# A change to a kernel

A Trainium2 kernel in raw Bass. Each change is traced through the code before it is run; then its result is given, and at the end why.

## The inputs

The reference program's inputs, by name, type and shape:

~~~text
x: float32 [16, 512, 256]
adj: int32 [16, 512, 512]
L0_gnn_attn_w: float32 [3, 512]
L0_gnn_attn_b: float32 [3]
L0_gnn_W1: float32 [3, 256, 1024]
L0_gnn_b1: float32 [3, 1024]
L0_gnn_W2: float32 [3, 1024, 256]
L0_gnn_b2: float32 [3, 256]
L0_gnn_g1: float32 [3, 256]
L0_gnn_beta1: float32 [3, 256]
L0_gnn_g2: float32 [3, 256]
L0_gnn_beta2: float32 [3, 256]
L1_gnn_W: float32 [256, 256]
L1_gnn_a: float32 [512, 1]
~~~

## The kernel

This version passes the check below. Parts that the changes do not touch are left out, as marked.

~~~python
from contextlib import ExitStack
import concourse.bass as bass
from concourse import mybir
F32 = mybir.dt.float32
F32R = mybir.dt.float32r
BF16 = mybir.dt.bfloat16
I32 = mybir.dt.int32
ALU = mybir.AluOpType
ACT = mybir.ActivationFunctionType
P = 128
EPS = 1e-5
SLOPE = 0.2
MASKED = -1e30
class Counted:
    def __init__(self, sem, per, unit):
        self.sem, self.per, self.unit = sem, per, unit
    def at(self, step, k=None):
        return step * (self.per * self.unit) + (self.per if k is None else k) * self.unit
def begun(value):
    return not isinstance(value, int) or value > 0
def gnn_program(nc, x, adj, attn_w, attn_b, W1, b1, W2, b2, g1, beta1, g2, beta2, Wl, al, out):
    B, N, D = x.shape
    LAYERS, _, F = W1.shape
    NC = N // P
    KC = D // P
    FC = F // P
    STEPS = 2 * LAYERS
    PAIRS = B // 2
    RING = 3
    LAST = LAYERS - 1
    BY_VECTOR = (1, 3, 4)
    BY_POOL = tuple(f for f in range(FC) if f not in BY_VECTOR)
    def lo_turn(f):
        return (1, BY_VECTOR.index(f) + 1) if f in BY_VECTOR else (0, BY_POOL.index(f) + 1)
    with ExitStack() as ctx:
        def sb(name, shape, dt):
            return ctx.enter_context(nc.sbuf_tensor(name, shape, dt))
        def sem(name, per=1, unit=1):
            return Counted(ctx.enter_context(nc.semaphore(name)), per, unit)
# ... lines 40 to 44 left out
        VECS = LAYERS * (FC + 2 * KC)
# ... lines 46 to 93 left out
        o_tmp = sb("o_tmp", [P, 2, D], F32)
# ... lines 95 to 111 left out
        def bank(name):
            return ctx.enter_context(nc.psum_tensor(name, [P, 512], F32))
        ps_u = [bank("ps_u0"), bank("ps_u1")]
        ps_d = [bank("ps_d0"), bank("ps_d1")]
        ps_a = [bank("ps_a0"), bank("ps_a1")]
        ps_t = [bank("ps_t0"), bank("ps_t1")]
        loaded = sem("loaded", 1, 16)
        weights_in = [sem(f"weights_in{i}", 1, 16) for i in range(2)]
# ... lines 120 to 133 left out
        mask_pe = sem("mask_pe", NC + 1)
        mask_ready = sem("mask_ready", NC + 1)
        s_ready = sem("s_ready")
        sj_bc = sem("sj_bc")
# ... lines 138 to 145 left out
        rsum_ready = sem("rsum_ready", NC)
        y_ready = sem("y_ready", NC)
        ln1_chain = sem("ln1_chain", 4)
        ln1_rstd = sem("ln1_rstd")
# ... lines 150 to 184 left out
        o_done = sem("o_done", NC)
        o_low = sem("o_low", NC)
        o_leaky = sem("o_leaky", NC)
        o_ready = sem("o_ready", NC)
        stored = [sem(f"stored{side}", NC, 16) for side in range(2)]
        block = ctx.enter_context(nc.Block())
# ... lines 191 to 195 left out
        SETUP = 4 + 4 * (LAYERS - 1) + 2 * KC
        SMALL = 10
        def staged(i):
            _, _, _, k, n = weight_loads[i]
            return stage[min(i, 1)][:, 0:k * n].rearrange("p (k n) -> p k n", k=k)
        def each_pair(engine, body):
            body(0, True, PAIRS == 1)
            if PAIRS > 2:
                with engine.Fori(1, PAIRS - 1) as pair:
                    body(pair, False, False)
            if PAIRS > 1:
                body(PAIRS - 1, False, True)
        def slots(pair, first, last):
            for layer in range(LAYERS):
                for side in range(2):
                    n = pair * STEPS + 2 * layer + side
                    final = None
                    if side == 1 and layer == LAST:
                        final = pair * 2
                    if side == 0 and layer == 0 and not first:
                        final = pair * 2 - 1
                    prepare = pair * 2 + 2 + side if layer == LAST and not last else None
                    attend = not (side == 1 and layer == LAST and last)
                    yield n, side, layer, final, prepare, attend, (layer + side) % LAYERS
        @block.sync
        def _(sp):
# ... lines 222 to 226 left out
                (w_last[:, :, 0:D], Wl.rearrange("(k p) f -> p k f", p=P)),
                (a_row, al.rearrange("(t d) o -> o t d", t=2).broadcast_to([P, 2, D])),
                (g2_row[:, :, :], g2.rearrange("(o l) d -> o l d", o=1).broadcast_to([P, LAYERS, D])),
                (beta2_row[:, :, :], beta2.rearrange("(o l) d -> o l d", o=1).broadcast_to([P, LAYERS, D])),
                (b2_two, b2.rearrange("(o l) d -> o l d", o=1).broadcast_to([2, LAYERS, D])),
                (bias_col[:, 0, :], attn_b.rearrange("(o l) -> o l", o=1).broadcast_to([P, LAYERS])),
            ]
            assert len(small) == SMALL
            def load_weights(i):
                if i >= 2:
                    sp.wait_ge(w_low.sem, w_low.at(i - 1))
                sp.dma_start(staged(i), weight_loads[i][0]).then_inc(weights_in[i % 2].sem, 16)
            def load_input(g, side, step_before):
                if step_before is not None:
                    sp.wait_ge(y_ready.sem, y_ready.at(step_before))
                sp.dma_start(x_nat[:, side, :, 0:D], x[g].rearrange("(c p) d -> p c d", p=P)).then_inc(x_loaded[side].sem, 16)
                load_adjacency(g, range(NC))
            def load_adjacency(g, chunks):
                for c in chunks:
                    if begun(self_added.at(g, c - 1)):
                        sp.wait_ge(self_added.sem, self_added.at(g, c - 1))
                    sp.dma_start(adj_in[:, c % 2, :], adj[g][c * P:(c + 1) * P, :]).then_inc(adj_loaded[c % 2].sem, 16)
            def load_residual(pair, side):
                g = pair * 2 + side
                if begun(stored[side].at(pair - 1)):
                    sp.wait_ge(stored[side].sem, stored[side].at(pair - 1))
                sp.dma_start(x_res[:, side, :, :], x[g].rearrange("(c p) d -> p c d", p=P)).then_inc(res_loaded[side].sem, 16)
            def store(g, side):
                for c in range(NC):
                    sp.wait_ge(o_ready.sem, o_ready.at(g, c + 1))
                    sp.dma_start(out[g][c * P:(c + 1) * P, :], x_res[:, side, c, :]).then_inc(stored[side].sem, 16)
            load_adjacency(0, (0, 1))
            sp.wait_ge(consts.sem, consts.at(0))
            sp.dma_start(x_nat[:, 0, :, 0:D], x[0].rearrange("(c p) d -> p c d", p=P)).then_inc(x_loaded[0].sem, 16)
            for dst, src in small:
                sp.dma_start(dst, src).then_inc(loaded.sem, 16)
            load_adjacency(0, (2, 3))
            load_weights(0)
            load_weights(1)
            load_input(1, 1, None)
            def pair_body(pair, first, last):
                for n, side, layer, final, prepare, attend, _ in slots(pair, first, last):
                    if layer == 0 and not first:
                        store(pair * 2 - 2 + side, side)
                    if first and n + 2 < len(weight_loads):
                        load_weights(n + 2)
                    if layer == LAST:
                        if first and side == 0:
                            sp.wait_ge(w_low.sem, w_low.at(len(weight_loads) - 1))
                        load_residual(pair, side)
                    if prepare is not None:
                        load_input(prepare, side, n)
            each_pair(sp, pair_body)
            for side in range(2):
                store(B - 2 + side, side)
            for side in range(2):
                sp.wait_ge(stored[side].sem, stored[side].at(PAIRS - 1))
        @block.tensor
        def _(pe):
            def columns_to_rows(dst, col):
                for c in range(NC):
                    last = pe.transpose(dst[:, c * P:(c + 1) * P], col[:, c:c + 1].broadcast_to([P, P]),
                                        ident[:, :])
                return last
            def mask_transposes(g, side, chunks):
                for c in chunks:
                    view = ps_t[c % 2][:, :].bitcast(BF16)
                    if c >= 2:
                        pe.wait_ge(mask_ready.sem, mask_ready.at(g, c - 1))
                    if c < NC:
                        pe.wait_ge(nat_ready.sem, nat_ready.at(g, c + 1))
                    for j in range(NC):
                        block = mask_nat[:, side, c, j * P:(j + 1) * P] if c < NC else diag_nat[:, j, :]
                        last = pe.transpose(view[:, j * P:(j + 1) * P], block, ident_b[:, :])
                    last.then_inc(mask_pe.sem, 1)
            def scores_row(n):
                pe.wait_ge(s_ready.sem, s_ready.at(n))
                columns_to_rows(ps_t[0], s_j).then_inc(sj_bc.sem, 1)
            def bound_rows(n):
                pe.wait_ge(row_chain.sem, row_chain.at(n))
                columns_to_rows(ps_t[0], low).then_inc(rows_bc.sem, 1)
                columns_to_rows(ps_t[1], high).then_inc(rows_bc.sem, 1)
            def attend_out(n, side, layer, g, late):
                if layer == 0:
                    pe.wait_ge(x0_ready.sem, x0_ready.at(g))
                else:
                    pe.wait_ge(x_ready.sem, x_ready.at(n - 2))
                for c in range(NC):
                    if c >= 2:
                        pe.wait_ge(y_ready.sem, y_ready.at(n, c - 1))
                    elif late is not None:
                        pe.wait_ge(o_leaky.sem, o_leaky.at(late, NC - 1 + c))
                    elif begun(y_ready.at(n - 1)):
                        pe.wait_ge(y_ready.sem, y_ready.at(n - 1))
                    for j in range(NC):
                        if c == 0:
                            pe.wait_ge(p_ready.sem, p_ready.at(n, j + 1))
                        last = pe.matmul(ps_a[c % 2][:, 0:D + 1], probs[:, j, c * P:(c + 1) * P], x_nat[:, side, j, :],
                                         start=(j == 0), stop=(j == NC - 1))
                    last.then_inc(agg_done.sem, 1)
            def turn_tokens(source, applied, turned, step):
                for c in range(NC):
                    pe.wait_ge(applied.sem, applied.at(step, c + 1))
                    for k in range(KC):
                        last = pe.transpose(ps_t[k][:, c * P:(c + 1) * P], source[:, c, k * P:(k + 1) * P], ident[:, :])
                        if c == NC - 1:
                            last.then_inc(turned.sem, 1)
            def up_first(n, layer):
# ... lines 335 to 342 left out
                for f in range(2):
# ... lines 344 to 348 left out
                    last.then_inc(u_done.sem, 1)
            def up(n, layer, f):
                pe.wait_ge(gelu_done.sem, gelu_done.at(n, f - 1))
                lhs = slice(f * P, (f + 1) * P)
                terms = [(w, h, k) for k in range(KC) for w, h in ((w1_hi, h_hi), (w1_hi, h_lo), (w1_lo, h_hi))]
                for i, (w, h, k) in enumerate(terms):
                    last = pe.matmul(ps_u[f % 2][:, :], w[:, layer, k, lhs], h[:, k, :],
                                     start=(i == 0), stop=(i == len(terms) - 1))
                last.then_inc(u_done.sem, 1)
            def residual(n, layer):
                for c in range(NC):
# ... lines 360 to 368 left out
                    pe.matmul(dst[:, cols:cols + D], ones_r[:, :], b2_parts[:, layer, :], start=False, stop=False,
                              skip_group_check=True)
            def down(n, layer, f):
                if f == 0:
                    residual(n, layer)
                by, turn = lo_turn(f)
                pe.wait_ge(lo_done[by].sem, lo_done[by].at(n, turn))
                r = f % RING
                for c in range(NC):
                    cols = (c % 2) * D
                    tok = slice(c * P, (c + 1) * P)
                    for i, (h, w) in enumerate(((gelu_hi, w2_hi), (gelu_hi, w2_lo), (gelu_lo, w2_hi))):
                        last = pe.matmul(ps_d[c // 2][:, cols:cols + D], h[:, r, tok], w[:, layer, f, :],
                                         start=False, stop=(f == FC - 1 and i == 2), skip_group_check=True)
                    if f == FC - 1 and c % 2 == 1:
                        last.then_inc(d_done.sem, 1)
                    if f < FC - 1 and c == NC - 1:
                        last.then_inc(d_used.sem, 1)
            def project(g, n):
                pe.wait_ge(g_act.sem, g_act.at(g))
                for c in range(NC):
                    if c >= 2:
                        pe.wait_ge(wh_copy.sem, wh_copy.at(g, c - 1))
                    else:
                        pe.wait_ge(y_ready.sem, y_ready.at(n, NC - 1 + c))
                    for k in range(KC):
                        last = pe.matmul(ps_a[c % 2][:, 0:D + 2], h_last[:, k, c * P:(c + 1) * P], w_last[:, k, :],
                                         start=(k == 0), stop=(k == KC - 1))
                    last.then_inc(wh_done.sem, 1)
            def final_rows(g):
                pe.wait_ge(wh_copy.sem, wh_copy.at(g))
                columns_to_rows(ps_a[1], wh[:, :, D]).then_inc(g_rows.sem, 1)
            def final_out(g, chunks):
                pe.wait_ge(wh_scaled.sem, wh_scaled.at(g))
                for c in chunks:
                    if c >= 2:
                        pe.wait_ge(o_leaky.sem, o_leaky.at(g, c - 1))
                    for j in range(NC):
                        last = pe.matmul(ps_a[c % 2][:, 0:D], probs[:, j, c * P:(c + 1) * P], wh[:, j, 0:D],
                                         start=(j == 0), stop=(j == NC - 1))
                    last.then_inc(o_done.sem, 1)
            pe.wait_ge(consts.sem, consts.at(2))
            mask_transposes(0, 0, range(NC + 1))
            pe.wait_ge(mask_ready.sem, mask_ready.at(0, NC + 1))
            scores_row(0)
            bound_rows(0)
            pe.wait_ge(loaded.sem, loaded.at(SMALL - 1))
            pe.transpose(ps_u[0][:, 0:VECS], vec_rows, ident[0:VECS, 0:VECS]).then_inc(vec_tr.sem, 1)
            attend_out(0, 0, 0, 0, None)
            mask_transposes(1, 1, range(NC + 1))
            pe.wait_ge(mask_ready.sem, mask_ready.at(1, NC + 1))
            turn_tokens(normed, ln1_apply, h_tr, 0)
            pe.wait_ge(setup_v.sem, setup_v.at(SETUP - 1))
            def regular_slot(n, side, layer, late, prepare, graph_a, layer_a):
                up_first(n, layer)
                up(n, layer, 2)
                up(n, layer, 3)
                down(n, layer, 0)
                pe.wait_ge(h_act.sem, h_act.at(n))
                if late is None:
                    scores_row(n + 1)
                down(n, layer, 1)
                up(n, layer, 4)
                if late is not None:
                    scores_row(n + 1)
                    final_out(late, range(NC))
                down(n, layer, 2)
                bound_rows(n + 1)
                up(n, layer, 5)
                down(n, layer, 3)
                up(n, layer, 6)
                attend_out(n + 1, 1 - side, layer_a, graph_a, late)
                pe.wait_ge(q_ready.sem, q_ready.at(n + 1))
                if prepare is not None:
                    mask_transposes(prepare, 0, (0, 1))
                down(n, layer, 4)
                if prepare is not None:
                    mask_transposes(prepare, 0, (2, 3))
                up(n, layer, 7)
                if prepare is not None:
                    mask_transposes(prepare, 0, (4,))
                down(n, layer, 5)
                if prepare is not None:
                    pe.wait_ge(mask_ready.sem, mask_ready.at(prepare, NC + 1))
                turn_tokens(normed, ln1_apply, h_tr, n + 1)
                down(n, layer, 6)
                down(n, layer, 7)
            def final_slot(n, side, layer, final, late, attend, graph_a, layer_a):
                up_first(n, layer)
                pe.wait_ge(h_act.sem, h_act.at(n))
                up(n, layer, 2)
                up(n, layer, 3)
                if late is not None:
                    mask_transposes(graph_a, 1, (0, 1))
                down(n, layer, 0)
                down(n, layer, 1)
                if late is not None:
                    mask_transposes(graph_a, 1, (2, 3))
                up(n, layer, 4)
                if late is not None:
                    final_out(late, (0, 1))
                    mask_transposes(graph_a, 1, (4,))
                down(n, layer, 2)
                if late is not None:
                    final_out(late, (2, 3))
                    pe.wait_ge(mask_ready.sem, mask_ready.at(graph_a, NC + 1))
                    scores_row(n + 1)
                if attend and late is None:
                    scores_row(n + 1)
                up(n, layer, 5)
                down(n, layer, 3)
                if attend:
                    bound_rows(n + 1)
                up(n, layer, 6)
                down(n, layer, 4)
                up(n, layer, 7)
                if attend:
                    attend_out(n + 1, 1 - side, layer_a, graph_a, late)
                turn_tokens(wh, lng_apply, g_tr, final)
                down(n, layer, 5)
                project(final, n + 1 if attend else n)
                final_rows(final)
                if attend:
                    turn_tokens(normed, ln1_apply, h_tr, n + 1)
                down(n, layer, 6)
                down(n, layer, 7)
            def pair_body(pair, first, last):
                for n, side, layer, final, prepare, attend, layer_a in slots(pair, first, last):
                    graph_a = pair * 2 + 1 if side == 0 else pair * 2 + 2
                    late = pair * 2 - 2 + side if layer == 0 and not first else None
                    if first and side == 0:
                        pe.wait_ge(w_high.sem, w_high.at(2 * layer + 1))
                        pe.wait_ge(w_low.sem, w_low.at(2 * layer + 1))
                    if final is None:
                        regular_slot(n, side, layer, late, prepare if side == 0 else None, graph_a, layer_a)
                    else:
                        final_slot(n, side, layer, final, late, attend, graph_a, layer_a)
            each_pair(pe, pair_body)
            final_out(B - 2, range(NC))
            turn_tokens(wh, lng_apply, g_tr, B - 1)
            pe.wait_ge(o_leaky.sem, o_leaky.at(B - 2))
            project(B - 1, B * LAYERS - 1)
            final_rows(B - 1)
            final_out(B - 1, range(NC))
        @block.scalar
        def _(act):
            def mask_copies(g, side, chunks):
                if begun(mask_g_ready.at(g - 2)):
                    act.wait_ge(mask_g_ready.sem, mask_g_ready.at(g - 2))
                for c in chunks:
                    act.wait_ge(mask_pe.sem, mask_pe.at(g, c + 1))
                    src = ps_t[c % 2][:, :].bitcast(BF16)[:, 0:N].rearrange("p (j i) -> p j i", i=P)
                    dst = mask_t[:, side, :, c * P:(c + 1) * P] if c < NC else diag_t[:, side, :, :]
                    act.activation(dst, src, ACT.Copy).then_inc(mask_ready.sem, 1)
            def input_apply(g, side):
                act.wait_ge(ln0_shift.sem, ln0_shift.at(g))
                for c in range(NC):
                    last = act.activation(x_nat[:, side, c, 0:D], x_nat[:, side, c, 0:D], ACT.Relu,
                                          bias=x0_shift[:, c:c + 1], scale=rstd[:, c:c + 1])
                last.then_inc(x0_ready.sem, 1)
            def low_row(n):
                act.wait_ge(rows_bc.sem, rows_bc.at(n, 1))
                act.activation(low_sb[:, :], ps_t[0][:, :], ACT.Copy).then_inc(low_ready.sem, 1)
            def exps(n):
                for j in range(NC):
                    act.wait_ge(q_masked[j % 2].sem, q_masked[j % 2].at(n, j // 2 + 1))
                    act.activation(probs[:, j, :], probs[:, j, :], ACT.Exp, bias=s_j2[:, j:j + 1]).then_inc(p_ready.sem, 1)
            def h_split(n, layer):
                for k in range(KC):
                    act.wait_ge(h_tr.sem, h_tr.at(n, k + 1))
                    act.activation(h_hi[:, k, :], ps_t[k][:, :], ACT.Identity,
                                   bias=beta1_col[:, layer, k:k + 1], scale=g1_col[:, layer, k:k + 1]).then_inc(hi_ready.sem, 1)
                    act.activation(h_full[:, k, :], ps_t[k][:, :], ACT.Identity, bias=beta1_col[:, layer, k:k + 1],
                                   scale=g1_col[:, layer, k:k + 1]).then_inc(h_act.sem, 1)
            def gelu(n, layer, f):
                act.wait_ge(u_done.sem, u_done.at(n, f + 1))
                by, turn = lo_turn((f - 2) % FC)
                step = n if f >= 2 else n - 1
                if begun(lo_done[by].at(step, turn)):
                    act.wait_ge(lo_done[by].sem, lo_done[by].at(step, turn))
                full = act.activation(g_full[:, f % 2, :], ps_u[f % 2][:, :], ACT.Gelu, bias=b1_col[:, layer, f:f + 1])
                if f == 0:
                    full.then_inc(gelu_done.sem, 1)
                    return
                if f >= RING:
                    act.wait_ge(d_used.sem, d_used.at(n, f - RING + 1))
                act.activation(gelu_hi[:, f % RING, :], ps_u[f % 2][:, :], ACT.Gelu,
                               bias=b1_col[:, layer, f:f + 1]).then_inc(gelu_done.sem, 1)
            def final_h(g):
                for k in range(KC):
                    act.wait_ge(g_tr.sem, g_tr.at(g, k + 1))
                    act.activation(h_last[:, k, :], ps_t[k][:, :], ACT.Relu).then_inc(g_act.sem, 1)
            def final_wh(g):
                for c in range(NC):
                    act.wait_ge(wh_done.sem, wh_done.at(g, c + 1))
                    act.activation(wh[:, c, :], ps_a[c % 2][:, 0:D + 2], ACT.Copy).then_inc(wh_copy.sem, 1)
            def final_low(g):
                act.wait_ge(g_rows.sem, g_rows.at(g))
                act.activation(low_sb[:, :], ps_a[1][:, :], ACT.Copy, scale=SLOPE).then_inc(g_low.sem, 1)
            def final_exps(g):
                for j in range(NC):
                    act.wait_ge(g_neg.sem, g_neg.at(g, j + 1))
                    act.activation(probs[:, j, :], probs[:, j, :], ACT.Exp, bias=col_neg[:, j:j + 1],
                                   accum_out=col_sum[:, j:j + 1]).then_inc(g_exp.sem, 1)
            def high_part(i):
                act.wait_ge(weights_in[i % 2].sem, weights_in[i % 2].at(i // 2))
                act.activation(weight_loads[i][1], staged(i), ACT.Copy).then_inc(w_high.sem, 1)
            mask_copies(0, 0, range(NC + 1))
            input_apply(0, 0)
            high_part(0)
# ... lines 579 to 582 left out
            exps(0)
            mask_copies(1, 1, range(NC + 1))
            act.wait_ge(vec_ready.sem, vec_ready.at(0))
            h_split(0, 0)
            def pair_body(pair, first, last):
                for n, side, layer, final, prepare, attend, layer_a in slots(pair, first, last):
                    late = pair * 2 - 2 + side if layer == 0 and not first else None
                    masks_y = pair * 2 + 1 if side == 0 and late is not None else None
                    masks_x = prepare if side == 0 else None
                    gelu(n, layer, 0)
                    gelu(n, layer, 1)
                    gelu(n, layer, 2)
                    if late is not None:
                        final_exps(late)
                    if masks_y is not None:
                        mask_copies(masks_y, 1, (0, 1))
                    if masks_y is not None:
                        mask_copies(masks_y, 1, (2, 3))
                    if attend and layer_a == 0:
                        input_apply(pair * 2 + 1 + side, 1 - side)
                    gelu(n, layer, 3)
                    if first and n + 2 < len(weight_loads):
                        high_part(n + 2)
                    gelu(n, layer, 4)
                    if masks_y is not None:
                        mask_copies(masks_y, 1, (4,))
                    if final is not None:
                        gelu(n, layer, 5)
                    if attend:
                        low_row(n + 1)
                        exps(n + 1)
                    if final is None:
                        gelu(n, layer, 5)
                    gelu(n, layer, 6)
                    if final is not None:
                        final_h(final)
                    if masks_x is not None:
                        mask_copies(masks_x, 0, (0, 1))
                    if masks_x is not None:
                        mask_copies(masks_x, 0, (2, 3))
                    gelu(n, layer, 7)
                    if final is not None:
                        final_wh(final)
                        final_low(final)
                    if masks_x is not None:
                        mask_copies(masks_x, 0, (4,))
                    if attend:
                        h_split(n + 1, layer_a)
            each_pair(act, pair_body)
            final_exps(B - 2)
            final_h(B - 1)
            final_wh(B - 1)
            final_low(B - 1)
            final_exps(B - 1)
        @block.vector
        def _(dve):
            def norm_stats(source, chain, idx):
                for c in range(NC):
                    last = dve.bn_stats(stats[:, c, :], source(c))
                last.then_inc(chain.sem, 1)
                variance(chain, idx)
            def variance(chain, idx):
                dve.wait_ge(chain.sem, chain.at(idx, 1))
                dve.tensor_tensor(mean_sum[:, :], stats[:, :, 1], stats[:, :, 4], ALU.add)
                dve.tensor_tensor(mean_gap[:, :], stats[:, :, 1], stats[:, :, 4], ALU.subtract)
                dve.scalar_tensor_tensor(out=squares[:, :], in0=stats[:, :, 2], scalar=D * EPS,
                                         in1=stats[:, :, 5], op0=ALU.add, op1=ALU.add).then_inc(chain.sem, 1)
                dve.wait_ge(chain.sem, chain.at(idx, 2))
                dve.tensor_scalar(mean[:, :], mean_sum[:, :], 0.5, None, ALU.mult)
                dve.scalar_tensor_tensor(out=gap_sq[:, :], in0=mean_gap[:, :], scalar=0.25,
                                         in1=mean_gap[:, :], op0=ALU.mult, op1=ALU.mult).then_inc(chain.sem, 1)
                dve.wait_ge(chain.sem, chain.at(idx, 3))
                dve.scalar_tensor_tensor(out=var_eps[:, :], in0=squares[:, :], scalar=1.0 / D,
                                         in1=gap_sq[:, :], op0=ALU.mult, op1=ALU.add).then_inc(chain.sem, 1)
            def prepare_masks(g, side, chunks):
                for c in chunks:
                    blk = slice(c * P, (c + 1) * P)
                    dve.wait_ge(adj_loaded[c % 2].sem, adj_loaded[c % 2].at(g, c // 2 + 1))
                    dve.tensor_scalar(mask_nat[:, side, c, :], adj_in[:, c % 2, :], 0.0, MASKED, ALU.is_le, ALU.mult)
                    dve.tensor_scalar(diag_nat[:, c, :], adj_in[:, c % 2, blk], 0.0, MASKED, ALU.is_le, ALU.mult)
                    dve.tensor_tensor(adj_self[:, :], adj_in[:, c % 2, blk], ident[:, :], ALU.add).then_inc(self_added.sem, 1)
                    dve.wait_ge(self_added.sem, self_added.at(g, c + 1))
                    dve.tensor_scalar(mask_nat[:, side, c, blk], adj_self[:, :], 0.0, MASKED,
                                      ALU.is_le, ALU.mult).then_inc(nat_ready.sem, 1)
                    dve.wait_ge(nat_ready.sem, nat_ready.at(g, c + 1))
            def prepare_x(g, side, pair, meanwhile=None, late=None):
                dve.wait_ge(x_loaded[side].sem, x_loaded[side].at(pair))
                norm_stats(lambda c: x_nat[:, side, c, 0:D], ln0_chain, g)
                if meanwhile is not None:
                    gelu_rest(meanwhile, 1)
                if late is not None:
                    final_scale(late)
                dve.wait_ge(ln0_rstd.sem, ln0_rstd.at(g))
                dve.scalar_tensor_tensor(out=x0_shift[:, :], in0=mean[:, :], scalar=-1.0, in1=rstd[:, :],
                                         op0=ALU.mult, op1=ALU.mult).then_inc(ln0_shift.sem, 1)
            def token_dots(source, row_i, row_j, init_i, init_j, to_i, to_j):
                for c in range(NC):
                    dve.tensor_tensor_reduce(junk[:, 2 * c * D:(2 * c + 1) * D], source(c), row_i, 1.0, init_i,
                                             ALU.mult, ALU.add, to_i[:, c:c + 1])
                    last = dve.tensor_tensor_reduce(junk[:, (2 * c + 1) * D:(2 * c + 2) * D], source(c), row_j, 1.0,
                                                    init_j, ALU.mult, ALU.add, to_j[:, c:c + 1])
                return last
            def neighbour_max(n, side):
# ... lines 686 to 688 left out
                for c in range(NC):
                    last = dve.tensor_tensor_reduce(junk[:, c * N:(c + 1) * N], ps_t[0][:, :], mask_nat[:, side, c, :],
                                                    1.0, -3e38, ALU.add, ALU.max, s_max[:, c:c + 1])
                last.then_inc(max_ready.sem, 1)
# ... lines 693 to 701 left out
            def bounded_scores(n, side, graph_before=None):
# ... lines 703 to 708 left out
                def masked(j):
                    dve.wait_ge(q_ready.sem, q_ready.at(n, j + 1))
                    dve.tensor_tensor(probs[:, j, :], probs[:, j, :], mask_t[:, side, j, :],
                                      ALU.add).then_inc(q_masked[1].sem, 1)
                for j in range(NC):
                    dve.scalar_tensor_tensor(out=probs[:, j, :], in0=ps_t[1][:, :], scalar=s_j8[:, j:j + 1],
                                             in1=low_sb[:, :], op0=ALU.add, op1=ALU.max).then_inc(q_ready.sem, 1)
                    if j >= 2 and j % 2 == 0:
                        masked(j - 1)
                masked(NC - 1)
            def attention_sum(n, side, final=None, prepare=None):
                for c in range(NC):
                    dve.wait_ge(agg_done.sem, agg_done.at(n, c + 1))
                    dve.reciprocal(r_sum[:, c:c + 1], ps_a[c % 2][:, D:D + 1]).then_inc(rsum_ready.sem, 1)
                    dve.wait_ge(rsum_ready.sem, rsum_ready.at(n, c + 1))
                    dve.scalar_tensor_tensor(out=normed[:, c, :], in0=ps_a[c % 2][:, 0:D],
                                             scalar=r_sum[:, c:c + 1], in1=x_nat[:, side, c, 0:D],
                                             op0=ALU.mult, op1=ALU.add).then_inc(y_ready.sem, 1)
                    dve.wait_ge(y_ready.sem, y_ready.at(n, c + 1))
                    last = dve.bn_stats(stats[:, c, :], normed[:, c, :])
                    if c == NC - 1:
                        last.then_inc(ln1_chain.sem, 1)
                    if final is not None and 2 * c < NC:
                        final_apply(final, side, (2 * c, 2 * c + 1))
                    if prepare is not None:
                        prepare_masks(prepare, 1 - side, (c,))
                variance(ln1_chain, n)
            def attention_norm(n):
                dve.wait_ge(ln1_rstd.sem, ln1_rstd.at(n))
                for c in range(NC):
                    dve.tensor_scalar(normed[:, c, :], normed[:, c, :], mean[:, c:c + 1], rstd[:, c:c + 1],
                                      ALU.subtract, ALU.mult).then_inc(ln1_apply.sem, 1)
                dve.wait_ge(ln1_apply.sem, ln1_apply.at(n))
            def h_rest(n):
                for k in range(KC):
                    dve.wait_ge(h_act.sem, h_act.at(n, k + 1))
                    dve.tensor_tensor(h_lo[:, k, :], h_full[:, k, :],
                                      h_hi[:, k, :].bitcast(F32), ALU.subtract).then_inc(h_ready.sem, 1)
                dve.wait_ge(h_ready.sem, h_ready.at(n))
            def gelu_high(n):
                dve.wait_ge(gelu_done.sem, gelu_done.at(n, 1))
                dve.tensor_copy(gelu_hi[:, 0, :], g_full[:, 0, :]).then_inc(hi0_done.sem, 1)
            def gelu_rest(n, f):
                dve.wait_ge(gelu_done.sem, gelu_done.at(n, f + 1))
                dve.tensor_tensor(gelu_lo[:, f % RING, :], g_full[:, f % 2, :],
                                  gelu_hi[:, f % RING, :].bitcast(F32), ALU.subtract).then_inc(lo_done[1].sem, 1)
            def ff_norm(n, meanwhile=()):
                def source(c):
                    return ps_d[c // 2][:, (c % 2) * D:(c % 2 + 1) * D]
# ... lines 758 to 774 left out
            def layer_scores(n, layer, side, g):
                def source(c):
                    return x_nat[:, side, c, 0:D] if layer == 0 else normed[:, c, :]
                if layer == 0:
                    dve.wait_ge(x0_ready.sem, x0_ready.at(g))
                token_dots(source, attn_row[:, layer, 0, :], attn_row[:, layer, 1, :],
                           bias_col[:, 0, layer:layer + 1], 0.0 if layer == 0 else bias_col[:, 1, layer:layer + 1],
                           s_i, s_j).then_inc(s_ready.sem, 1)
                dve.wait_ge(s_ready.sem, s_ready.at(n))
            def final_norm(g, n, side):
                dve.wait_ge(x_ready.sem, x_ready.at(n))
                norm_stats(lambda c: x_res[:, side, c, :], lng_chain, g)
            def final_apply(g, side, chunks):
                dve.wait_ge(lng_rstd.sem, lng_rstd.at(g))
                for c in chunks:
                    dve.tensor_scalar(wh[:, c, 0:D], x_res[:, side, c, :], mean[:, c:c + 1], rstd[:, c:c + 1],
                                      ALU.subtract, ALU.mult).then_inc(lng_apply.sem, 1)
                if c == NC - 1:
                    dve.wait_ge(lng_apply.sem, lng_apply.at(g))
            def final_mask(g, side):
                dve.tensor_copy(mask_g[:, :, :], mask_t[:, side, :, :]).then_inc(mask_g_ready.sem, 1)
                dve.wait_ge(mask_g_ready.sem, mask_g_ready.at(g, 1))
                for c in range(NC):
                    last = dve.tensor_copy(mask_g[:, c, c * P:(c + 1) * P], diag_t[:, side, c, :])
                last.then_inc(mask_g_ready.sem, 1)
                dve.wait_ge(mask_g_ready.sem, mask_g_ready.at(g, 2))
            def final_bounded(g, first_chunk):
                def scores(j):
                    dve.scalar_tensor_tensor(out=probs[:, j, :], in0=ps_a[1][:, :], scalar=sg_j8[:, j:j + 1],
                                             in1=low_sb[:, :], op0=ALU.add, op1=ALU.max).then_inc(g_q.sem, 1)
                def greatest(j):
                    dve.tensor_tensor_reduce(probs[:, j, :], probs[:, j, :], mask_g[:, j, :], 1.0,
                                             -3e38, ALU.add, ALU.max, col_max[:, j:j + 1]).then_inc(g_max.sem, 1)
                def negate(j):
                    dve.wait_ge(g_max.sem, g_max.at(g, j + 1))
                    dve.tensor_scalar(col_neg[:, j:j + 1], col_max[:, j:j + 1], -1.0, None, ALU.mult).then_inc(g_neg.sem, 1)
                scores(first_chunk)
                dve.wait_ge(g_q.sem, g_q.at(g, first_chunk + 1))
                scores(first_chunk + 1)
                greatest(first_chunk)
                dve.wait_ge(g_q.sem, g_q.at(g, first_chunk + 2))
                negate(first_chunk)
                greatest(first_chunk + 1)
                negate(first_chunk + 1)
            def final_begin(g, n):
                dve.wait_ge(g_low.sem, g_low.at(g))
                dve.wait_ge(g_rows.sem, g_rows.at(g))
                dve.tensor_scalar(sg_j8[:, :], wh[:, :, D + 1], 1.0 - SLOPE, None, ALU.mult).then_inc(sg_scaled.sem, 1)
                dve.wait_ge(sg_scaled.sem, sg_scaled.at(g))
                dve.wait_ge(agg_done.sem, agg_done.at(n))
                final_bounded(g, 0)
            def final_scale(g):
                dve.wait_ge(g_exp.sem, g_exp.at(g))
                dve.reciprocal(col_r[:, :], col_sum[:, :]).then_inc(g_r.sem, 1)
                dve.wait_ge(g_r.sem, g_r.at(g))
                for c in range(NC):
                    last = dve.tensor_scalar(wh[:, c, 0:D], wh[:, c, 0:D], col_r[:, c:c + 1], None, ALU.mult)
                last.then_inc(wh_scaled.sem, 1)
            def final_leaky(g, chunks):
                for c in chunks:
                    dve.wait_ge(o_done.sem, o_done.at(g, c + 1))
                    if c >= 2:
                        dve.wait_ge(o_ready.sem, o_ready.at(g, c - 1))
                    dve.tensor_scalar(o_tmp[:, c % 2, :], ps_a[c % 2][:, 0:D], SLOPE, None, ALU.mult).then_inc(o_low.sem, 1)
                    dve.wait_ge(o_low.sem, o_low.at(g, c + 1))
                    dve.tensor_tensor(o_tmp[:, c % 2, :], ps_a[c % 2][:, 0:D], o_tmp[:, c % 2, :],
                                      ALU.max).then_inc(o_leaky.sem, 1)
            dve.wait_ge(consts.sem, consts.at(2))
# ... lines 843 to 848 left out
            def step(instruction):
                instruction.then_inc(setup_v.sem, 1)
                count[0] += 1
                dve.wait_ge(setup_v.sem, setup_v.at(count[0] - 1))
# ... lines 853 to 870 left out
            assert count[0] == SETUP
            attention_sum(0, 0, prepare=1)
            attention_norm(0)
            h_rest(0)
            def pair_body(pair, first, last):
                for n, side, layer, final, prepare, attend, layer_a in slots(pair, first, last):
                    other = 1 - side
                    graph_a = pair * 2 + 1 if side == 0 else pair * 2 + 2
# ... lines 879 to 887 left out
                    if attend and layer_a == 0:
                        prepare_x(graph_a, other, pair + side, n if late is None else None, late)
                    if prepare is not None and side == 1:
                        prepare_masks(prepare, side, (0, 1))
                    if attend:
                        layer_scores(n + 1, layer_a, other, graph_a)
# ... lines 894 to 897 left out
                    if late is not None and side == 1:
                        final_scale(late)
                    if late is not None and side == 0:
                        gelu_rest(n, 3)
                        final_leaky(late, range(NC))
                    if attend:
                        neighbour_max(n + 1, other)
                    if late is not None and side == 1:
                        final_leaky(late, range(NC))
                    if final is None:
                        gelu_rest(n, 3)
                    gelu_rest(n, 4)
                    if attend:
                        bounded_scores(n + 1, other, late)
                    if layer == LAST and side == 0:
                        final_mask(pair * 2, 0)
                    if final is not None:
                        final_norm(final, n - 1, other)
                    if attend:
                        attention_sum(n + 1, other, final, prepare if side == 0 else None)
                        attention_norm(n + 1)
                    else:
                        final_apply(final, other, range(NC))
                    if prepare is not None and side == 1:
                        prepare_masks(prepare, side, (2, 3))
                    if final is not None:
                        final_begin(final, n + 1 if attend else n)
                    if attend:
                        h_rest(n + 1)
            each_pair(dve, pair_body)
            ff_norm(B * LAYERS - 1)
            final_bounded(B - 2, 2)
            final_mask(B - 1, 1)
            final_scale(B - 2)
            final_leaky(B - 2, range(NC))
            final_norm(B - 1, B * LAYERS - 1, 1)
            final_apply(B - 1, 1, range(NC))
            final_begin(B - 1, B * LAYERS - 1)
            final_bounded(B - 1, 2)
            final_scale(B - 1)
            final_leaky(B - 1, range(NC))
        @block.gpsimd
        def _(pool):
            def inverse_root(chain, idx, done):
                pool.wait_ge(chain.sem, chain.at(idx))
                pool.tensor_tensor(rstd[:, :], var_eps[:, :], minus_half[:, :], ALU.pow).then_inc(done.sem, 1)
            def layer_input(n, side, layer, step=None):
                pool.wait_ge(ln2_apply.sem, ln2_apply.at(n))
                row = g2_row[:, layer:layer + 1, :].broadcast_to([P, NC, D])
                if layer < LAST:
                    target = x_nat[:, side, :, 0:D]
                    pool.tensor_tensor(target, normed[:, :, :], row, ALU.mult).then_inc(x_scaled.sem, 1)
                    pool.wait_ge(x_scaled.sem, x_scaled.at(n))
                    shift = beta2_row[:, layer:layer + 1, :].broadcast_to([P, NC, D])
                    pool.tensor_tensor(target, target, shift, ALU.add).then_inc(x_ready.sem, 1)
                else:
                    if step is not None:
                        gelu_rest(step, 2)
                    pool.tensor_tensor(normed[:, :, :], normed[:, :, :], row, ALU.mult).then_inc(x_scaled.sem, 1)
                    pool.wait_ge(x_scaled.sem, x_scaled.at(n))
                    pool.tensor_tensor(x_res[:, side, :, :], x_res[:, side, :, :], normed[:, :, :],
                                       ALU.add).then_inc(x_ready.sem, 1)
            def residual_shift(pair, side):
                g = pair * 2 + side
                pool.wait_ge(res_loaded[side].sem, res_loaded[side].at(pair))
                row = beta2_row[:, LAST:LAST + 1, :].broadcast_to([P, NC, D])
                pool.tensor_tensor(x_res[:, side, :, :], x_res[:, side, :, :], row, ALU.add).then_inc(res_beta.sem, 1)
                pool.wait_ge(res_beta.sem, res_beta.at(g))
            def gelu_rest(n, f):
                if f == 0:
                    pool.wait_ge(hi0_done.sem, hi0_done.at(n))
                else:
                    pool.wait_ge(gelu_done.sem, gelu_done.at(n, f + 1))
                pool.tensor_tensor(gelu_lo[:, f % RING, :], g_full[:, f % 2, :],
                                   gelu_hi[:, f % RING, :].bitcast(F32), ALU.subtract).then_inc(lo_done[0].sem, 1)
            def mask_scores(n, side):
                for j in range(0, NC, 2):
                    pool.wait_ge(q_ready.sem, q_ready.at(n, j + 1))
                    pool.tensor_tensor(probs[:, j, :], probs[:, j, :], mask_t[:, side, j, :],
                                       ALU.add).then_inc(q_masked[0].sem, 1)
            def final_add(g, side):
                for c in range(NC):
                    pool.wait_ge(o_leaky.sem, o_leaky.at(g, c + 1))
                    pool.tensor_tensor(x_res[:, side, c, :], x_res[:, side, c, :], o_tmp[:, c % 2, :],
                                       ALU.add).then_inc(o_ready.sem, 1)
            pool.memset(ident[:, :], 0.0)
            pool.memset(ones_f, 1.0)
# ... lines 985 to 994 left out
            def low_part(i):
                pool.wait_ge(w_high.sem, w_high.at(i))
                pool.tensor_tensor(weight_loads[i][2], staged(i), weight_loads[i][1].bitcast(F32),
                                   ALU.subtract).then_inc(w_low.sem, 1)
# ... lines 999 to 1003 left out
            def pair_body(pair, first, last):
                for n, side, layer, final, prepare, attend, layer_a in slots(pair, first, last):
                    other = 1 - side
                    graph_a = pair * 2 + 1 if side == 0 else pair * 2 + 2
                    late = pair * 2 - 2 + side if layer == 0 and not first else None
                    begins = first and side == 0 and layer == 0
                    if not begins:
                        inverse_root(ln2_chain, n - 1, ln2_rstd)
                    gelu_rest(n, 0)
                    if attend and layer_a == 0:
                        inverse_root(ln0_chain, graph_a, ln0_rstd)
                    if final is not None:
                        layer_input(n - 1, other, LAST, n)
                    else:
                        if not begins:
                            layer_input(n - 1, other, layer - 1 + side)
                        gelu_rest(n, 2)
                    if late is not None:
                        final_add(late, side)
                    if attend:
                        mask_scores(n + 1, other)
                    if final is not None:
                        inverse_root(lng_chain, final, lng_rstd)
                    gelu_rest(n, 5)
                    gelu_rest(n, 6)
                    if first and n + 2 < len(weight_loads):
                        low_part(n + 2)
                    if layer == LAST:
                        residual_shift(pair, side)
                    if attend:
                        inverse_root(ln1_chain, n + 1, ln1_rstd)
                    gelu_rest(n, 7)
            each_pair(pool, pair_body)
            inverse_root(ln2_chain, B * LAYERS - 1, ln2_rstd)
            final_add(B - 2, 0)
            layer_input(B * LAYERS - 1, 1, LAST)
            inverse_root(lng_chain, B - 1, lng_rstd)
            final_add(B - 1, 1)
_INS = ["x", "adj", "L0_gnn_attn_w", "L0_gnn_attn_b", "L0_gnn_W1", "L0_gnn_b1", "L0_gnn_W2", "L0_gnn_b2",
        "L0_gnn_g1", "L0_gnn_beta1", "L0_gnn_g2", "L0_gnn_beta2", "L1_gnn_W", "L1_gnn_a"]
def kernel(**inputs):
    import numpy as np
    import concourse.bacc as bacc
    from concourse.bass_utils import run_bass_kernel_spmd
    nc = bacc.Bacc("TRN2", target_bir_lowering=False, num_devices=1)
    arrays, args = {}, []
    for name in _INS:
        array = np.ascontiguousarray(inputs[name])
        arrays[f"{name}_dram"] = array
        args.append(nc.dram_tensor(f"{name}_dram", array.shape, mybir.dt.from_np(array.dtype),
                                   kind="ExternalInput").ap())
    out = nc.dram_tensor("out_dram", arrays["x_dram"].shape, F32, kind="ExternalOutput").ap()
    gnn_program(nc, *args, out)
    result = run_bass_kernel_spmd(nc, [arrays], core_ids=[0])
    return result.results[0]["out_dram"]
~~~

## The check

Each version is built for the chip and then run in the instruction-level simulator with its race detector on. The run must end, and the outputs must be finite and agree with the reference within bounds. A version can fail by a data race, a semaphore race, a deadlock, NaN or inf, wrong values, a read of memory that it has not written, or a refusal by the build. The simulator fills memory that was never written with NaN and refuses most reads of bytes that still belong to an earlier tile. The race detector takes semaphore waits and drains, with what follows from them, as order. Queue order serves between TensorE's matmuls and transposes, except in the row-tile case below; on another engine it does not order a compute instruction's write after an earlier compute instruction's read, whatever the distance. It also counts as data races, when nothing orders them, two engines on one PSUM bank and 32-partition quadrant, reads included; two matmuls from different row tiles of one tiling mode into one bank and quadrant; and two Pool instructions in which different Q7 cores both read or both write the same 16 partitions, the cores being counted from each operand's start partition. A wait on an engine's compute instruction covers its earlier compute instructions. Most reads of SBUF or PSUM bytes last written under another tensor's name are refused, padding included.

## Change 1, to the kernel above

~~~diff
--- before.py
+++ after.py
@@ -288,9 +288,9 @@
                     last = pe.transpose(dst[:, c * P:(c + 1) * P], col[:, c:c + 1].broadcast_to([P, P]),
                                         ident[:, :])
                 return last
-            def mask_transposes(g, side, chunks):
+            def mask_transposes(g, side, chunks, bank=None):
                 for c in chunks:
-                    view = ps_t[c % 2][:, :].bitcast(BF16)
+                    view = (ps_t[c % 2] if bank is None else bank)[:, :].bitcast(BF16)
                     if c >= 2:
                         pe.wait_ge(mask_ready.sem, mask_ready.at(g, c - 1))
                     if c < NC:
@@ -439,17 +439,19 @@
                 up(n, layer, 6)
                 attend_out(n + 1, 1 - side, layer_a, graph_a, late)
                 pe.wait_ge(q_ready.sem, q_ready.at(n + 1))
-                if prepare is not None:
+                if prepare is None:
+                    down(n, layer, 4)
+                    up(n, layer, 7)
+                    down(n, layer, 5)
+                else:
+                    down(n, layer, 4)
                     mask_transposes(prepare, 0, (0, 1))
-                down(n, layer, 4)
-                if prepare is not None:
+                    up(n, layer, 7)
                     mask_transposes(prepare, 0, (2, 3))
-                up(n, layer, 7)
-                if prepare is not None:
-                    mask_transposes(prepare, 0, (4,))
-                down(n, layer, 5)
-                if prepare is not None:
-                    pe.wait_ge(mask_ready.sem, mask_ready.at(prepare, NC + 1))
+                    down(n, layer, 5)
+                    pe.wait_ge(y_ready.sem, y_ready.at(n + 1))
+                    mask_transposes(prepare, 0, (4,), ps_a[0])
+                    pe.wait_ge(mask_ready.sem, mask_ready.at(prepare, NC))
                 turn_tokens(normed, ln1_apply, h_tr, n + 1)
                 down(n, layer, 6)
                 down(n, layer, 7)
@@ -512,12 +514,12 @@
             final_out(B - 1, range(NC))
         @block.scalar
         def _(act):
-            def mask_copies(g, side, chunks):
+            def mask_copies(g, side, chunks, bank=None):
                 if begun(mask_g_ready.at(g - 2)):
                     act.wait_ge(mask_g_ready.sem, mask_g_ready.at(g - 2))
                 for c in chunks:
                     act.wait_ge(mask_pe.sem, mask_pe.at(g, c + 1))
-                    src = ps_t[c % 2][:, :].bitcast(BF16)[:, 0:N].rearrange("p (j i) -> p j i", i=P)
+                    src = (ps_t[c % 2] if bank is None else bank)[:, :].bitcast(BF16)[:, 0:N].rearrange("p (j i) -> p j i", i=P)
                     dst = mask_t[:, side, :, c * P:(c + 1) * P] if c < NC else diag_t[:, side, :, :]
                     act.activation(dst, src, ACT.Copy).then_inc(mask_ready.sem, 1)
             def input_apply(g, side):
@@ -618,14 +620,14 @@
                         final_h(final)
                     if masks_x is not None:
                         mask_copies(masks_x, 0, (0, 1))
+                    gelu(n, layer, 7)
                     if masks_x is not None:
                         mask_copies(masks_x, 0, (2, 3))
-                    gelu(n, layer, 7)
                     if final is not None:
                         final_wh(final)
                         final_low(final)
                     if masks_x is not None:
-                        mask_copies(masks_x, 0, (4,))
+                        mask_copies(masks_x, 0, (4,), ps_a[0])
                     if attend:
                         h_split(n + 1, layer_a)
             each_pair(act, pair_body)
@@ -929,8 +931,8 @@
             final_bounded(B - 2, 2)
             final_mask(B - 1, 1)
             final_scale(B - 2)
+            final_norm(B - 1, B * LAYERS - 1, 1)
             final_leaky(B - 2, range(NC))
-            final_norm(B - 1, B * LAYERS - 1, 1)
             final_apply(B - 1, 1, range(NC))
             final_begin(B - 1, B * LAYERS - 1)
             final_bounded(B - 1, 2)
@@ -1035,9 +1037,9 @@
                     gelu_rest(n, 7)
             each_pair(pool, pair_body)
             inverse_root(ln2_chain, B * LAYERS - 1, ln2_rstd)
-            final_add(B - 2, 0)
             layer_input(B * LAYERS - 1, 1, LAST)
             inverse_root(lng_chain, B - 1, lng_rstd)
+            final_add(B - 2, 0)
             final_add(B - 1, 1)
 _INS = ["x", "adj", "L0_gnn_attn_w", "L0_gnn_attn_b", "L0_gnn_W1", "L0_gnn_b1", "L0_gnn_W2", "L0_gnn_b2",
         "L0_gnn_g1", "L0_gnn_beta1", "L0_gnn_g2", "L0_gnn_beta2", "L1_gnn_W", "L1_gnn_a"]
~~~

### Trace

1. Hunks in order.
 - `mask_transposes` gains `bank=None`; its view is `ps_t[c % 2]` or the given bank.
 - `regular_slot`: with `prepare`, the order becomes down 4, masks (0,1), up 7, masks (2,3), down 5, a wait on `y_ready.at(n + 1)`, mask 4 into `ps_a[0]`, and a wait on `mask_ready.at(prepare, NC)` in place of `NC + 1`.
 - `mask_copies` gains `bank` likewise.
 - Scalar loop: `gelu(n, layer, 7)` moves ahead of copies (2,3); copy 4 reads `ps_a[0]`.
 - Vector tail: `final_norm(B - 1, ...)` moves ahead of `final_leaky(B - 2, ...)`.
 - Pool tail: `final_add(B - 2, 0)` moves behind `layer_input` and `inverse_root(lng_chain, B - 1, ...)`.

2. Legality of the new view. `ps_a[0]` is a [128, 512] fp32 bank, so its BF16 view has 1024 columns; four transposes fill 0:512 and the copy reads `[:, 0:N]` with N = 512, as NC = 4. Every byte read was written just before, under the same name. TensorE writes PSUM and ScalarE reads it, which the Trainium skill's PSUM page permits; transposes write the input dtype. Runs of 128 bf16 elements start on 4-byte boundaries. Legal.

3. Is `ps_a[0]` free when mask 4 lands? `attend_out(n + 1)` wrote it for c = 0 and c = 2. Vector reads it in `reciprocal` and in the instruction that ends `.then_inc(y_ready.sem, 1)`. The added `pe.wait_ge(y_ready.sem, y_ready.at(n + 1))` asks for all four increments of that step, so both reads of the bank are behind it. Closed by the added wait.

4. Does the weaker wait let `turn_tokens` overwrite an unread mask? It writes `ps_t[0]` and `ps_t[1]` (KC = 2, from two D-wide halves in a 512-column bank). Chunks 0 to 3 lie there, and `mask_ready.at(prepare, 4)` covers their copies. Chunk 4 is in another bank.

5. Who next writes `ps_a[0]`, and does that writer know that copy 4 has ended? With prepare set and side 0, the next slot is side 1 of the last layer, a `final_slot`. With several layers, late is None there, so its first `ps_a` write is `attend_out`. Before that stands `pe.wait_ge(h_act.sem, h_act.at(n))`, and ScalarE issues `h_split(n + 1, layer_a)` after copy 4. A wait on an engine's compute instruction covers its earlier compute instructions. `x0_ready.at(g)` gives the same order. No bank conflict.

6. Can the new interleaving hang? ScalarE runs copies 0, 1, then gelu 7, then copies 2, 3, 4. Gelu 7 needs `u_done.at(n, 8)` (up 7), `d_used.at(n, 5)` (down 4) and Pool's low part of f = 5. TensorE issues down 4, masks 0 and 1, and up 7 before mask 2 waits for `mask_ready` 1. Up 7 needs `gelu_done` 6, that is gelu 5. Down 5 needs Pool's f = 5, which depends on nothing later. The `y_ready` wait adds little: mask 3 already needs `nat_ready` 4, which Vector produces after the fourth `y_ready`. No cycle. Without prepare the order is down 4, up 7, down 5, as before.

7. Does Vector overwrite `diag_nat` before mask 4 reads it? Mask 4 precedes `turn_tokens`, whose `h_tr` feeds `h_act`; `h_rest(n + 1)` waits for that before the next slot's `prepare_masks`. The writes before the read are covered by `nat_ready.at(g, 4)`. Closed.

8. Vector tail: does `final_norm(B - 1)` overwrite statistics that are still read? It starts with `dve.wait_ge(x_ready.sem, x_ready.at(n))`. That increment is in Pool's `layer_input`, behind `ln2_apply.at(n)` and behind `inverse_root(ln2_chain, ...)`. So the earlier readers of `mean`, `rstd` and `var_eps` are covered. Part of `ff_norm` is left out, but its `ln2_apply` is what Pool waits on.

9. Can the two tails hang? Vector: scale B-2, norm B-1, leaky B-2. Pool: layer input, inverse root, add B-2. Leaky B-2 at c = 2 waits for `o_ready.at(B - 2, 1)`, from add B-2, which stands behind an inverse root that needs only `lng_chain`, already issued by Vector. TensorE's `final_out(B - 2)` at c = 2 waits for `o_leaky` 1. Progress holds.

10. What protects `o_tmp` between graphs B-2 and B-1? It has two slots, `o_tmp[:, c % 2, :]`. In `final_leaky` only `if c >= 2:` waits on `o_ready`; c = 0 and 1 have no wait of their own on Pool's readers. In leaky B-2, c = 2 waits for add 0 and c = 3 for add 1. Pool's adds 2 and 3 read slots 0 and 1 afterwards, and leaky B-1 at c = 0 and 1 writes those slots again.

11. Before the change Pool ran add B-2 before `layer_input`, so Vector's wait on `x_ready.at(B*LAYERS - 1)`, placed after leaky B-2, covered all four adds; `lng_rstd` covered them again. Now both increments precede the adds in Pool's queue, so neither wait says anything about adds 2 and 3.

12. Is there another path? Vector's waits after leaky B-2's last `o_ready` wait are:
 - `lng_rstd.at(B - 1)`: Pool, before the adds.
 - `lng_apply`, `sg_scaled`, `g_q`, `g_max`, `g_r`: Vector's own.
 - `g_low`, `g_exp`: ScalarE, which waits on `g_tr`, `wh_done`, `g_rows`, `g_neg`.
 - `g_rows`, `agg_done`, `o_done`: TensorE, which waits on `lng_apply`, `o_leaky.at(B - 2)`, `g_act`, `wh_copy`, `wh_scaled`, and `y_ready` of past steps.

 None of these producers waits for `o_ready` of adds 2 or 3. SP does, in `store`, but its `stored` increments are waited on only by SP. All the tail functions on these paths are printed.

13. So Vector's `dve.tensor_scalar(o_tmp[:, c % 2, :], ...)` for graph B-1, c = 0, writes slot 0 with nothing ordering it after Pool's add of graph B-2, c = 2, which reads slot 0; c = 1 against c = 3 is the same for slot 1. The long chain of projection and softmax between them makes a real overlap improbable, so the values would probably come out right. The detector counts order from waits, not elapsed time, and these are two engines on the same SBUF bytes.

14. Weighing. The PSUM move and the interleaving are closed by `y_ready`, `mask_ready` and `h_act`, and no deadlock appears. The one fault is the unordered write after read on `o_tmp` in the tail, present on every schedule as a missing order. The forecast is a data race on `o_tmp` between Vector's `final_leaky(B - 1)` and Pool's `final_add(B - 2, 0)`.

Verdict before the run: it fails with a data race (chance of passing: 5 in 100).

### Result

The version failed with a data race.

~~~text
RaceCondition: Single-core race (core 0)
WRITE(o_tmp) without proper synchronization with prior op READ(o_tmp) which is Pool instruction #654, but this WRITE is only synchronized with Pool instructions through #653.
Prior Instruction I-10976 :  PL TensorTensor wait:S[o_leaky]>=59 out=[dt.float32@x_res_set+512:[[2048, 128], [1, 256]]] in=[dt.float32@x_res_set+512:[[2048, 128], [1, 256]], dt.float32@o_tmp_set:[[512, 128], [1, 256]]] op=AluOpType.add  update:S[o_ready]++1
Current Instruction I-10249 : DVE TensorScalarPtr wait:S[o_done]>=61 out=[dt.float32@o_tmp_set:[[512, 128], [1, 256]]] in=[dt.float32@ps_a0_set:[[512, 128], [1, 256]], 0.2] op0=AluOpType.mult reverse0=False op1=AluOpType.bypass reverse1=False apply_transpose=False is_tensor_scalar_addr=False is_scalar_tensor_tensor=False is_tensor_tensor_scan=False negate_second_output=False  update:S[o_low]++1
~~~

## Trying a fix

Step 13 found this, with steps 10 to 12 behind it: Pool's o_leaky>=59 is `final_add` of graph 14, c = 2; Vector's o_done>=61 is `final_leaky` of graph 15, c = 0. The repair is to order all adds of B - 2 before that call; in-loop calls keep their order.

~~~diff
--- before.py
+++ after.py
@@ -938,4 +938,5 @@
             final_bounded(B - 1, 2)
             final_scale(B - 1)
+            dve.wait_ge(o_ready.sem, o_ready.at(B - 2))
             final_leaky(B - 1, range(NC))
         @block.gpsimd
~~~

The wait asks for 60, which includes all four adds of graph 14, so both slots of `o_tmp` are read before Vector writes them again. Those adds need only increments issued earlier, so no cycle arises. Increments 61 to 64 follow `o_leaky` increments issued behind the wait, so the semaphore is safe. The move to `ps_a[0]` remains covered by `y_ready` and `h_act`; a fault hidden by left-out lines is the remaining risk. Chance of passing: 93 in 100.

The patched version passed the check.

The run confirms that the added wait closes the `o_tmp` fault with the whole change kept, and that no second fault shows in the simulator; the patched version was not run on a chip. The patch cures the fault. It orders slightly more than the fault needs: c = 0 of the last `final_leaky` now also waits for Pool's add 3, which only c = 1 needs. No other printed place needs mending.

## Why change 1 failed

The deciding rule comes from the check: a wait on an engine's compute instruction covers that instruction and its earlier compute instructions, not its later ones. Before the change Pool issued `final_add(B - 2, 0)` ahead of `layer_input` and the last `inverse_root`, so Vector's waits on `x_ready` and `lng_rstd` covered all four adds. The Trainium skill's architecture page calls unsynchronised access to the same memory a real hazard, so a chip is exposed too. The long chain between probably keeps the two apart there, but this is inferred, since nothing was run on a chip.

The trace in hindsight. The forecast was right, by the real cause: steps 10 to 12 decided it, and they hold. Step 12's list of Vector's own waits leaves out `o_low` (leaky B-2, c = 3), which says nothing about Pool. The message confirms c = 0 against c = 2; the second pair in step 13, c = 1 against c = 3, is not named, and the added wait covers it as well. Step 8 leans on the left-out part of `ff_norm`. The doubts closed in steps 3 to 9 (the mask in `ps_a[0]`, the interleaving, the moved `final_norm`) are borne out in the simulator: the patched version leaves those lines alone and passes.

To carry over. When work on one engine moves behind an instruction whose increment another engine waits on, list what that wait used to cover by queue position, above all for a ring whose first slots have no wait of their own.
